# A change to a kernel

A Trainium2 kernel in raw Bass. Each change is traced through the code before it is run; then its result is given, and at the end why.

## The inputs

From the reference program:

~~~python
kernel_name = 'mk_perceiver_d2_seqx_r4_c92b39'
~~~

The reference program's inputs, by name, type and shape:

~~~text
x: float32 [64, 64, 256]
ctx_1024: float32 [64, 256, 256]
mask_Bx1xSxS2_ik1: int32 [64, 1, 64, 256]
L0_xattn_Wq: float32 [256, 1024]
L0_xattn_Wk: float32 [256, 1024]
L0_xattn_Wv: float32 [256, 1024]
L0_xattn_Wo: float32 [1024, 256]
L0_attn_wq: float32 [256, 256]
L0_attn_bq: float32 [256]
L0_attn_wk: float32 [256, 256]
L0_attn_bk: float32 [256]
L0_attn_wv: float32 [256, 256]
L0_attn_bv: float32 [256]
L0_attn_wo: float32 [256, 256]
L0_attn_bo: float32 [256]
L0_ffn_norm1_w: float32 [256]
L0_ffn_w1: float32 [1024, 256]
L0_ffn_act_scale: float32 [1]
L0_ffn_act_bias: float32 [1]
L0_ffn_norm2_w: float32 [1024]
L0_ffn_w2: float32 [256, 1024]
L1_xattn_Wv: float32 [16, 16]
L1_xattn_Wk: float32 [16, 16]
L1_xattn_Wq: float32 [16, 16]
L1_xattn_Wo: float32 [256, 256]
L1_xattn_bo: float32 [256]
L1_attn_Wq: float32 [256, 256]
L1_attn_bq: float32 [256]
L1_attn_Wk: float32 [256, 256]
L1_attn_bk: float32 [256]
L1_attn_Wv: float32 [256, 256]
L1_attn_bv: float32 [256]
L1_attn_Wo: float32 [256, 256]
L1_attn_bo: float32 [256]
L1_ffn_gate_w: bfloat16 [32, 256]
L1_ffn_bias: float32 [32]
L1_ffn_W1: bfloat16 [32, 256, 128]
L1_ffn_W3: bfloat16 [32, 256, 128]
L1_ffn_W2: bfloat16 [32, 128, 256]
L1_ffn_sw1: bfloat16 [128, 256]
L1_ffn_sw3: bfloat16 [128, 256]
L1_ffn_sw2: bfloat16 [256, 128]
~~~

## The kernel

This version passes the check below. Parts that the changes do not touch are left out, as marked.

~~~python
from contextlib import ExitStack
import numpy as np
import concourse.bass as bass
from concourse import mybir
F32 = mybir.dt.float32
BF16 = mybir.dt.bfloat16
I32 = mybir.dt.int32
U32 = mybir.dt.uint32
ALU = mybir.AluOpType
ACT = mybir.ActivationFunctionType
AX = mybir.AxisListType
P = 128
S = 64
D = 256
DC = D // P
CTX = 256
KC = CTX // P
H = 16
PAIRS = H // 2
DH = 64
HD = D // H
FF = 1024
E = 32
TOPK = 4
EI = 128
CAP = 2 * (2 * 512) * TOPK // E
EPS = 1e-5
MAGIC = 12582912.0
# ... lines 29 to 32 left out
class Tile:
    def __init__(self, c, i=None):
        self.c, self.i = c, i
        self.par = c % 2
    def back(self, n):
        return Tile(self.c - n, self.i)
    @property
    def exists(self):
        return self.i is not None or self.c >= 0
    def count(self, per_tile, k):
        v = self.c * per_tile + k
        return v if self.i is None else self.i * (2 * per_tile) + v
    def loads(self):
        v = 16 * (self.c // 2 + 1)
        return v if self.i is None else self.i * 16 + v
    def landed(self, n):
        return self.loads() * n if self.i is None else self.i * (16 * n) + 16 * n * (self.c // 2 + 1)
    def row(self):
        return self.c if self.i is None else self.i * 2 + self.c
class Chain:
    def __init__(self, sem, steps):
        self.sem, self.index, n = sem, {}, 0
# ... lines 55 to 64 left out
        self.sem, self.per_tile = sem, per_tile
# ... lines 66 to 83 left out
N_STAGES = ["a_ln", "a_nx"]
A_STAGES = (["a_xt", "a_q"] + [("a_qp", c, g) for c in range(DC) for g in range(2)]
# ... lines 86 to 90 left out
B_STAGES = ["b_ln", "b_nx", "b_xt", "b_qkv", "b_ro", "b_qkt", "b_s", "b_tr", "b_av", "b_aot", "b_wo",
            "f_ln", "f_nx", "f_q1", "f_q2", "f_xt", "f_up", "f_w", "f_q3", "f_q4", "f_q5", "f_ht", "f_down"]
D_STAGES = (["d_ln", "d_nx", "d_xt", "d_g", ("d_s", 0)]
# ... lines 94 to 97 left out
C_STAGES = ["c_ln", "c_nx", "c_xt", "c_qkv", "c_km", "c_s", "c_tr", "c_av", "c_aot", "c_wo",
# ... lines 99 to 105 left out
STAGE_NAMES = {s[0] if isinstance(s, tuple) else s for s in N_STAGES + A_STAGES + B_STAGES + D_STAGES + C_STAGES}
# ... lines 107 to 109 left out
    for name, stages in streams.items():
# ... lines 111 to 119 left out
def build(nc, a):
    TILES = a["x"].shape[0] // P
    assert TILES % 2 == 0 and TILES >= 10
    ctx = ExitStack()
    with ctx:
        def sb(name, shape, dt=F32):
            return ctx.enter_context(nc.sbuf_tensor(name, shape, dt))
        def sem(name):
            return ctx.enter_context(nc.semaphore(name))
        def scratch(name, shape, dt=F32):
            return nc.dram_tensor(name, shape, dt, kind="Internal").ap()
        expert_in = scratch("expert_in", (E * CAP, D))
        places = scratch("places", (E * CAP, 2), I32)
        out_odd = scratch("out_odd", (TILES * P + CAP, D))
        psS = ctx.enter_context(nc.psum_tensor("psS", [P, 512], F32))
        psW = ctx.enter_context(nc.psum_tensor("psW", [P, 512], F32))
        psSW = [psS, psW]
        psB = ctx.enter_context(nc.psum_tensor("psB", [P, 2, 512], F32))
        psD = ctx.enter_context(nc.psum_tensor("psD", [P, 2, 512], F32))
        psC = ctx.enter_context(nc.psum_tensor("psC", [P, 2, 512], F32))
        class Area:
            def __init__(self, buffer):
                self.buffer, self.at = buffer, 0
            def cut(self, *shape, dt=F32):
# ... lines 144 to 151 left out
                return piece.rearrange(f"p ({' '.join(dims)}) -> p {' '.join(dims)}",
                                       **{k: v for k, v in zip(dims, shape)})
        qk = sb("qk", [P, DC, 2, H, S])
        raw = qk[:].rearrange("p c b h s -> p (c b h s)")
        area_c = sb("area_c", [P, 2048])
        cx = sb("cx", [P, 2, 2 * KC, D])
# ... lines 158 to 166 stand in the diff
            once.append((t, src))
            return t
        def spread(v, n):
# ... lines 170 to 176 stand in the diff
        rope_cos = const("rope_cos", [P, HD], a["c_rope_cos"])
        rope_sin = const("rope_sin", [P, HD], a["c_rope_sin"])
# ... lines 179 to 186 stand in the diff
        wqkv_b = sb("wqkv_b", [P, DC, 3 * D])
        for n, k in enumerate("qkv"):
            once.append((wqkv_b[:, :, n * D:(n + 1) * D], chunked(a["L0_attn_w" + k])))
            if k != "v":
                once.append((bqkv[:, n * D:(n + 1) * D], spread(a["L0_attn_b" + k], D)))
# ... lines 192 to 197 left out
        woT_x = const_for_setup([DC, D], chunked(a["L1_xattn_WoT"]))
# ... lines 199 to 212 left out
        gate_bf = const_for_setup([DC, E], chunked(a["L1_ffn_gate_wT"]), BF16)
        sw13_bf = setup.cut(DC, 2 * EI, dt=BF16)
        once.append((sw13_bf[:, :, 0:EI], chunked(a["L1_ffn_sw1T"])))
        once.append((sw13_bf[:, :, EI:2 * EI], chunked(a["L1_ffn_sw3T"])))
        sw2_bf = const_for_setup([D], a["L1_ffn_sw2T"], BF16)
        diag = setup.cut(3, P)
        diag_loads = [(diag[HD * h:HD * h + HD, n, HD * h:HD * h + HD], a["L1_xattn_W" + k])
                      for n, k in enumerate("qkv") for h in range(P // HD)]
        identb = sb("identb", [P, P], BF16)
        beforeb = sb("beforeb", [P, P], BF16)
        onesb = sb("onesb", [P, P], BF16)
        ones = sb("ones", [P, P])
        neg_half = sb("neg_half", [P, 1])
        carrier = sb("carrier", [P, 2])
        up_w = sb("up_w", [P, DC, FF], BF16)
        down_w = sb("down_w", [P, FF // P, D], BF16)
        wsum = sb("wsum", [P, 2])
        wmean = sb("wmean", [P, 2])
        wscale = sb("wscale", [P, 2])
        wdeq = sb("wdeq", [P, 2])
        gx = sb("gx", [P, P])
        vo = sb("vo", [P, DC, D])
        gate_w = sb("gate_w", [P, DC, E])
        sw13 = sb("sw13", [P, DC, 2 * EI])
        sw2 = sb("sw2", [P, D])
        xa = sb("xa", [P, 2, D])
# ... lines 239 to 241 left out
        qT = prTA[:].rearrange("p u k n -> p (u k n)").rearrange("p (j n) -> p j n", j=PAIRS)
        oT = qT
        prA = sb("prA", [P, 2, 2, CTX])
# ... lines 245 to 252 stand in the diff
        qkB = sb("qkB", [P, 2 * D])
        vB = sb("vB", [P, PAIRS, 2 * HD + 1])
        qTB = sb("kTB", [P, DC, P])
# ... lines 256 to 258 left out
        hid = sb("hid", [P, FF])
# ... lines 260 to 300 left out
        seen = sb("seen", [P, E], BF16)
        rt = sb("rt", [P, 8, TOPK])
        token = const("token", [P, 1], a["c_token"])
        row_meta = sb("row_meta", [P, 2, TOPK, 2], I32)
# ... lines 305 to 310 stand in the diff
        in_x = [sem(f"in_x{n}") for n in range(2)]
        in_cx = [sem(f"in_cx{n}") for n in range(2)]
        in_mask, in_cxD = sem("in_mask"), sem("in_cxD")
        out_part = [sem(f"out_part{n}") for n in range(2)]
        scattered = [sem(f"scattered{n}") for n in range(2)]
        late = Area(raw)
        ex_x, ex_y = late.cut(2, KC, D), late.cut(2, KC, D)
        ex_xT, ex_h = late.cut(2, DC, CAP), late.cut(2, 2, CAP)
        late = Area(cx[:].rearrange("p u k d -> p (u k d)"))
        ex_w13, ex_w2 = late.cut(2, DC, 2 * EI, dt=BF16), late.cut(2, D, dt=BF16)
        ex_meta = late.cut(E * KC, 2, dt=I32)
        late = Area(cxT[:].rearrange("p u c b k -> p (u c b k)"))
# ... lines 323 to 329 left out
        front = Chain(sem("front"), NORM + QKV_A)
# ... lines 331 to 361 left out
        ex_down_ps, ex_rows = Signal(sem("ex_down_ps"), 1), Signal(sem("ex_rows"), 1)
        ex_added = [sem(f"ex_added{n}") for n in range(ADDERS)]
        block = ctx.enter_context(nc.Block())
# ... lines 365 to 371 stand in the diff
                    tile = t.back(behind)
                    if name in stages and tile.exists and (tile.i is not None or tile.c < TILES):
                        stages[name](tile, *args)
                if extra is not None:
# ... lines 376 to 381 stand in the diff
            for c in range(TILES - 2, TILES + 5):
                body(Tile(c))
        def unit(u):
            return u // 4, u // 2 % 2, u % 2
        def skewed(eng, *parts):
            for c in range(E + max(lag for _, lag in parts)):
                for f, lag in parts:
                    x = Tile(c - lag)
                    if 0 <= x.c < E:
# ... lines 391 to 396 stand in the diff
            for dst, src in diag_loads:
                sp.dma_start(dst, src).then_inc(s_diag, 16)
# ... lines 399 to 413 stand in the diff
                    sp.wait_ge(mask_ready.sem, mask_ready.at(t.back(1), 0))
                for half in range(2):
                    sp.dma_start(mask[S * half:S * half + S], a["mask"][samples].rearrange("b q k -> q b k")
                                 ).then_inc(in_mask, 16)
                if t.back(1).exists:
                    sp.wait_ge(m_mixed_ps.sem, m_mixed_ps.at(t.back(1), QUADS - 1))
                sp.dma_start(cxD[:], a["ctx"][samples].rearrange("b (k p) d -> p (b k) d", p=P)).then_inc(in_cxD, 16)
# ... lines 421 to 423 left out
            def store(t):
                sp.wait_ge(route.sem, route.at(t, "put"))
                sp.dma_start(a["out"][bass.ts(t.row(), P), :], part[:, t.par, :]).then_inc(out_part[t.par], 16)
            def load_weights(e):
                p = e.par
                if e.back(2).exists:
                    sp.wait_ge(ex_weights.sem, ex_weights.at(e.back(2), 0))
                sp.dma_start(ex_w13[:, p, :, 0:EI], a["L1_ffn_W1"][bass.ts(e.c, D), :].rearrange("(c p) n -> p c n", p=P)
                             ).then_inc(ex_w_in[p], 16)
                sp.dma_start(ex_w13[:, p, :, EI:], a["L1_ffn_W3"][bass.ts(e.c, D), :].rearrange("(c p) n -> p c n", p=P)
# ... lines 434 to 440 stand in the diff
                    load_masked(masked_tile)
                if stored.exists and (t.i is not None or stored.c < TILES):
                    store(stored)
                if t.i is None and t.c == TILES + 1:
# ... lines 445 to 452 stand in the diff
                sp.wait_ge(scattered[p], 16 * 2 * TOPK * (TILES // 2))
            def load_rows(e):
                p = e.par
                if e.back(2).exists:
                    sp.wait_ge(ex_xT_ps.sem, ex_xT_ps.at(e.back(2), 0))
                sp.dma_start(ex_x[:, p], expert_in[bass.ts(e.c, CAP), :].rearrange("(k p) d -> p k d", p=P)
                             ).then_inc(ex_in[p], 16)
            def load_meta(n):
                rows = 8 * KC
                sp.dma_start(ex_meta[:, n * rows:(n + 1) * rows, :],
                             places[bass.ts(n, rows * P), :].rearrange("(g p) t -> p g t", p=P)).then_inc(ex_meta_in, 16)
# ... lines 464 to 470 left out
            for n in range(ADDERS):
                sp.wait_ge(ex_added[n], 16 * KC * (E // ADDERS))
            def load_sum(n):
                q = n % 4
                if n >= 4:
                    sp.wait_ge(sum_stored[q], 16 * (n // 4))
# ... lines 477 to 481 left out
            for q in range(4):
                sp.wait_ge(sum_stored[q], 16 * (TILES // 4 // 4))
        @block.tensor
# ... lines 485 to 501 stand in the diff
                return ins
            def project(out, lhsT, rhs):
                for c in range(DC):
# ... lines 505 to 510 stand in the diff
                turn(psW[:, 0:D], xnA[:]).then_inc(front.sem, 1)
            def a_q(t):
                pe.wait_ge(front.sem, front.at(t, "xnT"))
                for j in range(PAIRS):
# ... lines 515 to 525 left out
            def a_s(t, u):
                b, quarter = divmod(u, 4)
                if u == 0:
                    pe.wait_ge(front.sem, front.at(t, "qk3"))
                    pe.wait_ge(in_cx[t.par], t.landed(3))
# ... lines 531 to 547 left out
            def a_z(t, u):
                b = u // 4
                pe.wait_ge(probsT.sem, probsT.at(t, u))
                for c in range(DC):
                    for kc in range(KC):
                        ins = mm(psW[:, c * 2 * P:(c + 1) * 2 * P], cx[:, t.par, b * KC + kc, c * P:(c + 1) * P],
# ... lines 554 to 559 stand in the diff
                    j = h // 2
                    for c in range(DC):
                        ins = mm(psSW[j // 4][rows, (j % 4) * P:(j % 4 + 1) * P], wv[:, c, h * DH:(h + 1) * DH],
# ... lines 563 to 622 left out
                pe.wait_ge(rope.sem, rope.at(t, "heads"))
                turn(psB[:, 0, 0:D], aoB[:]).then_inc(rope.sem, 1)
            def b_wo(t):
# ... lines 626 to 631 stand in the diff
                    ins = pe.transpose(out[:, c * P:(c + 1) * P], hq[:, c * P:(c + 1) * P], identb[:])
                ins.then_inc(ffn.sem, 1)
            def f_up(t):
# ... lines 635 to 650 left out
            def d_xt(t):
# ... lines 652 to 654 left out
                turn(psD[:, 0, 0:D], xnD[:]).then_inc(masked.sem, 1)
# ... lines 656 to 696 left out
            def d_o(t):
                pe.wait_ge(masked_out.sem, masked_out.at(t, "headsT"))
                project(psD[:, 0, 0:D], aoTD, vo).then_inc(masked_out.sem, 1)
            def c_xt(t):
# ... lines 701 to 703 left out
                turn(psC[:, 0, 0:D], xnC[:]).then_inc(alib.sem, 1)
            def c_qkv(t):
# ... lines 706 to 710 left out
                values_both(psC[:, 1, :], xnTC, w_c).then_inc(alib.sem, 1)
            def c_s(t):
                pe.wait_ge(alib.sem, alib.at(t, "spread"))
                scores_small(psC, qTC, kBC).then_inc(alib.sem, 1)
            def c_tr(t):
                pe.wait_ge(alib.sem, alib.at(t, "exp"))
                probs_turn(psC, prC).then_inc(alib.sem, 1)
            def c_av(t):
                pe.wait_ge(alib.sem, alib.at(t, "pT"))
                values_small(psC, prTC, vC).then_inc(alib.sem, 1)
            def c_aot(t):
                pe.wait_ge(alib.sem, alib.at(t, "heads"))
                turn(psC[:, 0, 0:D], aoC[:]).then_inc(alib.sem, 1)
            def c_wo(t):
                pe.wait_ge(alib.sem, alib.at(t, "headsT"))
                project(psC[:, 1, 0:D], aoTC, wo_c).then_inc(alib.sem, 1)
            def m_xt(t):
# ... lines 728 to 733 stand in the diff
                project(psC[:, 1, 0:E], xnTC, gate_w).then_inc(route.sem, 1)
            def m_out(t):
                pe.wait_ge(route.sem, route.at(t, "gates"))
# ... lines 737 to 743 stand in the diff
                for c in range(DC):
                    for k in range(KC):
                        ins = pe.transpose(psB[:, p, (2 * c + k) * P:(2 * c + k + 1) * P],
                                           ex_x[:, p, k, c * P:(c + 1) * P], ident[:])
# ... lines 748 to 757 left out
            def expert_down(e):
                p = e.par
                pe.wait_ge(ex_act.sem, ex_act.at(e, "h"))
                for k in range(KC):
                    ins = mm(psC[:, p, k * D:(k + 1) * D], ex_h[:, p, 1, k * P:(k + 1) * P], ex_w2f[:, p, :], True, True)
                ins.then_inc(ex_down_ps.sem, 1)
            skewed(pe, (expert_turn, 0), (expert_up, 1), (expert_down, 2))
# ... lines 765 to 778 stand in the diff
            def a_q(t):
                act.wait_ge(front.sem, front.at(t, "qT_ps"))
# ... lines 781 to 786 stand in the diff
            def a_s(t, u):
                act.wait_ge(neg_max.sem, neg_max.at(t, u))
                for k in range(2):
                    ins = act.activation(prA[:, u % 2, k, :], psS[:, k * CTX:(k + 1) * CTX], ACT.Exp,
# ... lines 791 to 797 left out
            def a_tr(t, u):
# ... lines 799 to 801 left out
                copy(prTA[:, u % 2].rearrange("p k n -> p (k n)"), psW[:]).then_inc(probsT.sem, 1)
            def a_z(t, u):
                b, quarter = divmod(u, 4)
                act.wait_ge(mixed_ps.sem, mixed_ps.at(t, u))
                copy(qk[:, :, b, 4 * quarter:4 * quarter + 4, :],
                     psW[:].rearrange("p (c h s) -> p c h s", c=DC, h=4)).then_inc(mixed.sem, 1)
            def a_v(t):
                act.wait_ge(tail.sem, tail.at(t, "v_ps"))
                copy(oT[:, 0:4, :].rearrange("p j n -> p (j n)"), psS[:]).then_inc(tail.sem, 1)
# ... lines 811 to 866 left out
            def d_tr(t, u):
                g = u % 2
                act.wait_ge(m_probsT_ps.sem, m_probsT_ps.at(t, u))
                copy(prTD[:, g].rearrange("p s k n -> p (s k n)"), psD[:, g, :]).then_inc(m_probsT.sem, 1)
            def d_av(t, v):
                act.wait_ge(m_mixed_ps.sem, m_mixed_ps.at(t, v))
                copy(zD[:, v].rearrange("p h s -> p (h s)"), psD[:, 0, 0:P]).then_inc(m_mixed.sem, 1)
            def c_xt(t):
                act.wait_ge(alib.sem, alib.at(t, "xnT_ps"))
                copy(flat(xnTC), psC[:, 0, 0:D]).then_inc(alib.sem, 1)
# ... lines 877 to 885 left out
            def c_tr(t):
                act.wait_ge(alib.sem, alib.at(t, "pT_ps"))
                copy(prTC[:, 0].rearrange("p c n -> p (c n)"), psC[:, 0, :]).then_inc(alib.sem, 1)
            def c_aot(t):
                act.wait_ge(alib.sem, alib.at(t, "headsT_ps"))
                copy(flat(aoTC), psC[:, 0, 0:D]).then_inc(alib.sem, 1)
            def m_xt(t):
                act.wait_ge(route.sem, route.at(t, "xnT_ps"))
                copy(flat(xnTC), psC[:, 0, 0:D]).then_inc(route.sem, 1)
            def m_gu(t):
# ... lines 896 to 902 stand in the diff
                copy(flat(ex_xT[:, p]), psB[:, p, :]).then_inc(ex_xT_in.sem, 1)
            def expert_up(e):
                p = e.par
                act.wait_ge(ex_up_ps.sem, ex_up_ps.at(e, 0))
                act.activation(ex_h[:, p, 0, :], psSW[p][:, 0:CAP], ACT.Exp, scale=-1.0).then_inc(ex_exp.sem, 1)
            def expert_down(e):
                p = e.par
                if e.c == 0:
                    act.wait_ge(ex_meta_in, 16 * (E // 8))
# ... lines 912 to 924 left out
        def _(pool):
            below_last, bound = pool.to_reg(E * CAP - 2), pool.alloc_register("bound")
            below_spare = pool.to_reg(TILES * P + CAP - 2)
# ... lines 928 to 939 stand in the diff
                    pool.tensor_tensor(st[:, at + 1:at + 2], st[:, at:at + 1], neg_half[:], ALU.pow).then_inc(chain.sem, 1)
                return stage
            a_ln, b_ln, d_ln = rstd(front, stA), rstd(rope, stB), rstd(masked, stD)
# ... lines 943 to 945 left out
            def b_qkv(t):
# ... lines 947 to 950 left out
                for n in range(2):
                    pool.tensor_tensor(r[:, :, n, :], q[:, :, 1 - n, :],
                                       sin[:, n, :].unsqueeze(1).broadcast_to([P, 2 * H, HD // 2]), ALU.mult).then_inc(rope.sem, 1)
# ... lines 954 to 960 left out
            def d_sp(t):
                pool.wait_ge(masked_out.sem, masked_out.at(t, "inverse"))
                pool.tensor_tensor(inv_spread, smD[:, 2].unsqueeze(3).broadcast_to([P, 4, QUADS, S]),
                                   stacked[:].unsqueeze(1).unsqueeze(1).broadcast_to([P, 4, QUADS, S]), ALU.mult
# ... lines 965 to 971 stand in the diff
                for k in range(TOPK):
                    for table, src in ((expert_in, xnM[:, t.par, :]), (places, row_meta[:, t.par, k, :])):
                        pool.indirect_dma_start(
                            out=table, out_offset=bass.IndirectOffsetOnAxis(ap=put[:, t.par, k:k + 1].bitcast(U32), axis=0),
                            in_=src, in_offset=None, bounds_check=bound, oob_is_err=False,
                        ).then_inc(scattered[t.par], 16)
            run(pool, {k: v for k, v in locals().items() if k in STAGE_NAMES})
            for p in range(2):
                pool.wait_ge(out_part[p], 16 * (TILES // 2))
            for p in range(2):
                pool.wait_ge(scattered[p], 16 * 2 * TOPK * (TILES // 2))
            pool.wait_ge(s_tables, 16 * (2 + TILES * P // CAP + 1))
            pool.reg_add(bound, below_spare, 1)
            def expert_add(e):
                p = e.par
                if e.c == 0:
                    pool.wait_ge(ex_meta_in, 16 * (E // 8))
# ... lines 989 to 998 left out
        @block.vector
        def _(dve):
            def carry():
# ... lines 1002 to 1029 stand in the diff
                    dve.bn_stats(st[:, 0:6], src(t)).then_inc(chain.sem, 1)
                    dve.wait_ge(chain.sem, chain.at(t, "stats"))
                    carry()
                    dve.bn_aggr(st[:, 6:8], st[:, 0:6]).then_inc(chain.sem, 1)
                    dve.wait_ge(chain.sem, chain.at(t, "mean"))
                    dve.tensor_scalar(st[:, 8:9], st[:, 7:8], EPS, None, ALU.add).then_inc(chain.sem, 1)
                def normalised(t):
                    dve.wait_ge(chain.sem, chain.at(t, "rstd"))
                    dve.tensor_scalar(out(t), src(t), st[:, 6:7], st[:, 9:10], ALU.subtract, ALU.mult).then_inc(chain.sem, 1)
                return statistics, normalised
            def a_ready(t):
                dve.wait_ge(in_x[t.par], t.loads())
# ... lines 1042 to 1046 left out
            def a_qp(t, c, g):
                dve.wait_ge(front.sem, front.at(t, f"qk_ps{2 * c + g}"))
                dve.tensor_copy(qk[:, c, :, 8 * g + 1:8 * g + 8:2, :].rearrange("p b h s -> p h b s"),
                                psW[:].rearrange("p (h b s) -> p h b s", h=4, b=2)).then_inc(front.sem, 1)
# ... lines 1051 to 1054 left out
            def a_n(t, u):
                dve.wait_ge(exp_done.sem, exp_done.at(t, u))
                dve.reciprocal(smA[:, u % 2, 2, :], smA[:, u % 2, 1, :]).then_inc(inv_sum.sem, 1)
# ... lines 1058 to 1080 left out
            def heads_small(chain, t, ps, sm, out):
                dve.wait_ge(chain.sem, chain.at(t, "out_ps"))
                mixed_values = ps[:, :, 0:PAIRS * (2 * HD + 1)].rearrange("p n (j e) -> p n j e", j=PAIRS)
                dve.reciprocal(sm[:, 1, :].rearrange("p (n j) -> p n j", n=2), mixed_values[:, :, :, 2 * HD]).then_inc(chain.sem, 1)
                dve.wait_ge(chain.sem, chain.at(t, "inverse"))
                for b in range(2):
                    rows = slice(S * b, S * b + S)
                    dve.tensor_tensor(out[rows, :].rearrange("p (j n e) -> p n j e", n=2, e=HD),
                                      mixed_values[rows, :, :, b * HD:(b + 1) * HD],
                                      sm[rows, 1, :].rearrange("p (n j) -> p n j", n=2).unsqueeze(3).broadcast_to([S, 2, PAIRS, HD]),
                                      ALU.mult).then_inc(chain.sem, 1)
            def add_out(chain, t, ps, x, bias, out):
                dve.wait_ge(chain.sem, chain.at(t, "proj_ps"))
                dve.tensor_tensor(out, ps, x, ALU.add).then_inc(chain.sem, 1)
                dve.wait_ge(chain.sem, chain.at(t, "added"))
                dve.tensor_tensor(out, out, bias[:], ALU.add).then_inc(chain.sem, 1)
# ... lines 1097 to 1100 left out
            def biased_values(out, ps, bias):
                return dve.tensor_tensor(out[:, :, 0:2 * HD].rearrange("p j (b e) -> p b j e", b=2),
                                         ps.rearrange("p (b j e) -> p b j e", b=2, e=HD),
                                         bias[:].rearrange("p (j e) -> p j e", e=HD).unsqueeze(1).broadcast_to([P, 2, PAIRS, HD]),
                                         ALU.add)
# ... lines 1106 to 1113 stand in the diff
                dve.wait_ge(rope.sem, rope.at(t, "qkv"))
                dve.tensor_tensor(qcos.rearrange("p (h e) -> p h e", e=HD), qkB[:].rearrange("p (h e) -> p h e", e=HD),
                                  rope_cos[:].unsqueeze(1).broadcast_to([P, 2 * H, HD]), ALU.mult).then_inc(rope.sem, 1)
            def b_ro(t):
                dve.wait_ge(rope.sem, rope.at(t, "turned"))
                dve.tensor_tensor(qkB[:], qcos, rot, ALU.add).then_inc(rope.sem, 1)
# ... lines 1120 to 1132 left out
            def peak(t, tag, before_, g, n):
                dve.wait_ge(ffn.sem, ffn.at(t, before_))
                dve.tensor_scalar(col(17), col(16), 1.0 / n, 1e-8, ALU.mult, ALU.add).then_inc(ffn.sem, 1)
                dve.tensor_reduce(col(19), g, AX.X, ALU.max, apply_absolute_value=True).then_inc(ffn.sem, 1)
            def quantise(t, tag, g, n, w):
                dve.wait_ge(ffn.sem, ffn.at(t, tag + "rstd"))
                dve.tensor_scalar(col(20), col(19), col(18), EPS, ALU.mult, ALU.max).then_inc(ffn.sem, 1)
                dve.wait_ge(ffn.sem, ffn.at(t, tag + "guarded"))
                dve.reciprocal(col(21), col(20)).then_inc(ffn.sem, 1)
# ... lines 1142 to 1262 left out
            def m_g3(t):
# ... lines 1264 to 1268 left out
                dve.tensor_reduce(rt[:, 0, :], hot2[:], AX.X, ALU.add).then_inc(route.sem, 1)
                dve.wait_ge(route.sem, route.at(t, "weight"))
                dve.tensor_reduce(rt[:, 1, 0:1], rt[:, 0, :], AX.X, ALU.add).then_inc(route.sem, 1)
# ... lines 1272 to 1274 left out
                dve.reciprocal(rt[:, 1, 2:3], rt[:, 1, 1:2]).then_inc(route.sem, 1)
                dve.wait_ge(route.sem, route.at(t, "over_total"))
                dve.tensor_scalar(rt[:, 2, :], rt[:, 0, :], rt[:, 1, 2:3], None, ALU.mult).then_inc(route.sem, 1)
            def m_out(t):
                p = t.par
                dve.wait_ge(route.sem, route.at(t, "pos_ps"))
                dve.tensor_tensor(hot2[:], hot[:], psC[:, 1, 0:E].unsqueeze(1).broadcast_to([P, TOPK, E]), ALU.mult).then_inc(route.sem, 1)
                dve.tensor_tensor(part[:, p, :], psC[:, 0, 0:D], xc_of(t), ALU.add).then_inc(route.sem, 1)
                dve.wait_ge(route.sem, route.at(t, "hot_pos"))
                dve.tensor_reduce(rt[:, 3, :], hot2[:], AX.X, ALU.add).then_inc(route.sem, 1)
            def m_put(t):
                p = t.par
                dve.wait_ge(route.sem, route.at(t, "pos"))
                dve.tensor_tensor(seen[:], seen[:], sel[:], ALU.add).then_inc(route.sem, 1)
                dve.tensor_scalar(rt[:, 4, :], rt[:, 3, :], float(CAP), None, ALU.is_lt).then_inc(route.sem, 1)
                dve.tensor_scalar(rt[:, 5, :], rt[:, 3, :], float(CAP), FAR, ALU.is_ge, ALU.mult).then_inc(route.sem, 1)
                dve.tensor_scalar(rt[:, 6, :], topf[:, 0:TOPK], float(CAP), None, ALU.mult).then_inc(route.sem, 1)
                dve.tensor_scalar(row_meta[:, p, :, 0], topf[:, 0:TOPK], 0.0, token[:, 0:1], ALU.mult, ALU.add).then_inc(route.sem, 1)
                dve.wait_ge(route.sem, route.at(t, "limits"))
                dve.tensor_tensor(row_meta[:, p, :, 1].bitcast(F32), rt[:, 2, :], rt[:, 4, :], ALU.mult).then_inc(route.sem, 1)
                dve.tensor_tensor(rt[:, 7, :], rt[:, 6, :], rt[:, 5, :], ALU.add).then_inc(route.sem, 1)
# ... lines 1296 to 1302 stand in the diff
                if e.back(2).exists:
                    dve.wait_ge(ex_down_ps.sem, ex_down_ps.at(e.back(2), 0))
                dve.tensor_copy(ex_w2f[:, p, :], ex_w2[:, p, :])
                dve.tensor_copy(ex_w13f[:, p], ex_w13[:, p]).then_inc(ex_weights.sem, 1)
            def expert_up(e):
# ... lines 1308 to 1310 left out
                dve.tensor_scalar(h[:, 0, :], h[:, 0, :], 1.0, None, ALU.add).then_inc(ex_act.sem, 1)
                dve.wait_ge(ex_act.sem, ex_act.at(e, "plus1"))
                dve.reciprocal(h[:, 0, :], h[:, 0, :]).then_inc(ex_act.sem, 1)
                dve.wait_ge(ex_act.sem, ex_act.at(e, "inverse"))
                dve.tensor_tensor(h[:, 0, :], psSW[p][:, 0:CAP], h[:, 0, :], ALU.mult).then_inc(ex_act.sem, 1)
                dve.wait_ge(ex_act.sem, ex_act.at(e, "silu"))
                dve.tensor_tensor(h[:, 1, :], psSW[p][:, CAP:2 * CAP], h[:, 0, :], ALU.mult).then_inc(ex_act.sem, 1)
            skewed(dve, (expert_weights, 0), (expert_up, 1))
            for n in range(TILES // 4):
                dve.wait_ge(sum_loaded[n % 4], 32 * (n // 4 + 1))
                dve.tensor_tensor(sum_in[n % 4][:, 0], sum_in[n % 4][:, 0], sum_in[n % 4][:, 1], ALU.add).then_inc(sum_done, 1)
# ... lines 1322 to 1377 left out
~~~

## The check

Each version is built for the chip and then run in the instruction-level simulator with its race detector on. The run must end, and the outputs must be finite and agree with the reference within bounds. A version can fail by a data race, a semaphore race, a deadlock, NaN or inf, wrong values, a read of memory that it has not written, or a refusal by the build. The simulator fills memory that was never written with NaN and refuses most reads of bytes that still belong to an earlier tile.

## Change 1, to the kernel above

~~~diff
--- before.py
+++ after.py
@@ -158,9 +158,10 @@
         cxT = sb("cxT", [P, 2, DC, 2, CTX])
         setup = Area(area_c)
         once = []
-        def const(name, shape, src, dt=F32):
+        first, raw_loads = [], []
+        def const(name, shape, src, dt=F32, loads=once):
             t = sb(name, shape, dt)
-            once.append((t[:], src))
+            loads.append((t[:], src))
             return t
         def const_for_setup(shape, src, dt=F32):
             t = setup.cut(*shape, dt=dt)
@@ -170,7 +171,7 @@
             return v.rearrange("(a n) -> a n", a=1).broadcast_to([P, n])
         def chunked(w):
             return w.rearrange("(c p) n -> p c n", p=P)
-        ident = const("ident", [P, P], a["c_ident"])
+        ident = const("ident", [P, P], a["c_ident"], loads=first)
         head_mask = const("head_mask", [P, 4], a["c_head_mask"])
         before = const_for_setup([P], a["c_before"])
         expert_no = const("expert_no", [P, E], a["c_expert_no"])
@@ -179,8 +180,8 @@
         pick = const("pick", [P, 2, 32], a["c_pick"])
         stacked = const("stacked", [P, S], a["c_stacked"])
         alibi = const("alibi", [P, H * S], a["c_alibi"])
-        wq = const("wq", [P, DC, H * DH], chunked(a["L0_xattn_Wq"]))
-        wkT = const("wkT", [P, PAIRS, D], chunked(a["L0_xattn_WkT"]))
+        wq = const("wq", [P, DC, H * DH], chunked(a["L0_xattn_Wq"]), loads=first)
+        wkT = const("wkT", [P, PAIRS, D], chunked(a["L0_xattn_WkT"]), loads=first)
         wv = const("wv", [P, DC, H * DH], chunked(a["L0_xattn_Wv"]))
         wo = const("wo", [P, PAIRS, D], chunked(a["L0_xattn_Wo"]))
         bqkv = sb("bqkv", [P, 2 * D])
@@ -245,8 +246,8 @@
         smA = sb("smA", [P, 2, 3, 2])
         up_raw = raw[:, 0:DC * FF].rearrange("p (c n) -> p c n", c=DC)
         down_raw = raw[:, DC * FF:2 * DC * FF].rearrange("p (c n) -> p c n", n=D)
-        once.append((up_raw, chunked(a["L0_ffn_w1T"])))
-        once.append((down_raw, chunked(a["L0_ffn_w2T"])))
+        raw_loads.append((up_raw, chunked(a["L0_ffn_w1T"])))
+        raw_loads.append((down_raw, chunked(a["L0_ffn_w2T"])))
         xb = sb("xb", [P, 2, D])
         xnB, xnTB = sb("xnB", [P, D]), sb("xnTB", [P, DC, P])
         stB = sb("stB", [P, 32])
@@ -305,6 +306,7 @@
         put = sb("put", [P, 2, TOPK], I32)
         part = sb("part", [P, 2, D])
         s_once, s_diag, s_zero = sem("s_once"), sem("s_diag"), sem("s_zero")
+        s_first, s_raw = sem("s_first"), sem("s_raw")
         s_tables = sem("s_tables")
         s_setup_dve, s_setup_act = sem("s_setup_dve"), sem("s_setup_act")
         s_setup_pe, s_setup_pool = sem("s_setup_pe"), sem("s_setup_pool")
@@ -365,7 +367,7 @@
         ORDER = merged(N=N_STAGES, A=A_STAGES, B=B_STAGES, D=D_STAGES, C=C_STAGES)
         def added(e):
             return 16 * KC * (e.c // ADDERS + 1)
-        def run(eng, stages, extra=None):
+        def run(eng, stages, extra=None, early=None, late=None):
             def body(t):
                 for behind, stage in ORDER:
                     name, args = (stage[0], stage[1:]) if isinstance(stage, tuple) else (stage, ())
@@ -376,6 +378,10 @@
                     extra(t)
             for c in range(-1, 6):
                 body(Tile(c))
+                if c == -1 and early is not None:
+                    early()
+                if c == 0 and late is not None:
+                    late()
             with eng.Fori(0, (TILES - 8) // 2) as i:
                 body(Tile(6, i))
                 body(Tile(7, i))
@@ -391,6 +397,21 @@
                         f(x)
         @block.sync
         def _(sp):
+            def load_x(t):
+                sp.dma_start(xa[:, t.par, :], a["x"][bass.ts(t.row(), P), :]).then_inc(in_x[t.par], 16)
+            def load_context(t):
+                p = t.par
+                samples = bass.ts(t.row(), 2)
+                sp.dma_start(cx[:, p], a["ctx"][samples].rearrange("b (k p) d -> p (b k) d", p=P)).then_inc(in_cx[p], 16)
+                for b in range(2):
+                    sp.dma_start(cxT[:, p, :, b, :], a["ctxT"][t.row() * 2 + b].rearrange("(c p) k -> p c k", p=P)
+                                 ).then_inc(in_cx[p], 16)
+            load_x(Tile(0))
+            for dst, src in raw_loads:
+                sp.dma_start(dst, src).then_inc(s_raw, 16)
+            for dst, src in first:
+                sp.dma_start(dst, src).then_inc(s_first, 16)
+            load_context(Tile(0))
             for dst, src in once:
                 sp.dma_start(dst, src).then_inc(s_once, 16)
             sp.wait_ge(s_setup_pool, 2)
@@ -399,15 +420,10 @@
             sp.dma_start(places[:, :], a["c_places"]).then_inc(s_tables, 16)
             sp.dma_start(a["out"][TILES * P:, :], a["c_zero_rows"]).then_inc(s_tables, 16)
             def load(t):
-                p = t.par
-                samples = bass.ts(t.row(), 2)
                 if t.back(2).exists:
                     sp.wait_ge(tail.sem, tail.at(t.back(2), "x1"))
-                sp.dma_start(xa[:, p, :], a["x"][bass.ts(t.row(), P), :]).then_inc(in_x[p], 16)
-                sp.dma_start(cx[:, p], a["ctx"][samples].rearrange("b (k p) d -> p (b k) d", p=P)).then_inc(in_cx[p], 16)
-                for b in range(2):
-                    sp.dma_start(cxT[:, p, :, b, :], a["ctxT"][t.row() * 2 + b].rearrange("(c p) k -> p c k", p=P)
-                                 ).then_inc(in_cx[p], 16)
+                load_x(t)
+                load_context(t)
             def load_masked(t):
                 samples = bass.ts(t.row(), 2)
                 if t.back(1).exists:
@@ -434,7 +450,7 @@
                              ).then_inc(ex_w_in[p], 16)
                 sp.dma_start(ex_w2[:, p], a["L1_ffn_W2"][bass.ts(e.c, EI), :]).then_inc(ex_w_in[p], 16)
             def traffic(t):
-                if t.exists and (t.i is not None or t.c < TILES):
+                if t.exists and (t.i is not None or 1 <= t.c < TILES):
                     load(t)
                 masked_tile, stored = t.back(2), t.back(5)
                 if masked_tile.exists and (t.i is not None or masked_tile.c < TILES):
@@ -445,8 +461,11 @@
                     sp.wait_ge(tail.sem, tail.at(Tile(TILES - 1), "x1"))
                     load_weights(Tile(0))
                     load_weights(Tile(1))
-                if t.i is None and 1 <= t.c <= 5:
-                    for n in range(4 * (t.c - 1), min(4 * t.c, TILES * P // CAP + 1)):
+                if t.i is None and 1 <= t.c <= 2:
+                    for n in range(E // 2 * (t.c - 1), E // 2 * t.c):
+                        sp.dma_start(expert_in[bass.ts(n, CAP), :], a["c_zero_rows"]).then_inc(s_zero, 16)
+                if t.i is None and 3 <= t.c <= 4:
+                    for n in range(9 * (t.c - 3), min(9 * (t.c - 2), TILES * P // CAP + 1)):
                         sp.dma_start(out_odd[bass.ts(n, CAP), :], a["c_zero_rows"]).then_inc(s_tables, 16)
             run(sp, {}, traffic)
             for p in range(2):
@@ -485,17 +504,16 @@
         def _(pe):
             def mm(out, lhsT, rhs, first, last, **kw):
                 return pe.matmul(out, lhsT, rhs, start=first, stop=last, **kw)
-            pe.wait_ge(s_once, 16 * len(once))
-            pe.wait_ge(s_diag, 16 * len(diag_loads))
-            pe.wait_ge(s_setup_pool, 9)
+            pe.wait_ge(s_setup_pool, 8)
             pe.wait_ge(s_setup_dve, 2)
-            mm(psW[:, 0:2], ones[:], wsum[:], True, True)
-            mm(psW[:, P:2 * P], diag[:, 0, :], diag[:, 1, :], True, True).then_inc(s_setup_pe, 1)
-            for c in range(DC):
-                ins = mm(psS[:, c * D:(c + 1) * D], diag[:, 2, :], woT_x[:, c, :], True, True)
-            ins.then_inc(s_setup_pe, 1)
-            pe.wait_ge(s_setup_dve, 14)
-            pe.wait_ge(s_setup_act, 3)
+            mm(psD[:, 0, 0:2], ones[:], wsum[:], True, True).then_inc(s_setup_pe, 1)
+            def late():
+                pe.wait_ge(s_once, 16 * len(once))
+                pe.wait_ge(s_diag, 16 * len(diag_loads))
+                mm(psD[:, 1, 0:P], diag[:, 0, :], diag[:, 1, :], True, True).then_inc(s_setup_pe, 1)
+                for c in range(DC):
+                    ins = mm(psC[:, 0, c * D:(c + 1) * D], diag[:, 2, :], woT_x[:, c, :], True, True)
+                ins.then_inc(s_setup_pe, 1)
             def turn(out, src, n=DC):
                 for c in range(n):
                     ins = pe.transpose(out[:, c * P:(c + 1) * P], src[:, c * P:(c + 1) * P], ident[:])
@@ -505,6 +523,8 @@
                     ins = mm(out, lhsT[:, c, :], rhs[:, c, :], c == 0, c == DC - 1)
                 return ins
             def a_xt(t):
+                if t.i is None and t.c == 0:
+                    pe.wait_ge(s_first, 16 * len(first))
                 pe.wait_ge(front.sem, front.at(t, "xn"))
                 if t.back(1).exists:
                     pe.wait_ge(tail.sem, tail.at(t.back(1), "x1"))
@@ -554,6 +574,8 @@
                                  prTA[:, u % 2, kc, :], kc == 0, kc == KC - 1)
                 ins.then_inc(mixed_ps.sem, 1)
             def a_v(t):
+                if t.i is None and t.c == 0:
+                    pe.wait_ge(s_once, 16 * len(once))
                 pe.wait_ge(mixed.sem, mixed.at(t, UNITS - 1))
                 for h in range(H):
                     rows = slice(DH * (h % 2), DH * (h % 2) + DH)
@@ -626,6 +648,8 @@
                 pe.wait_ge(rope.sem, rope.at(t, "headsT"))
                 project(psB[:, 1, 0:D], aoTB, wo_b).then_inc(rope.sem, 1)
             def f_xt(t):
+                if t.i is None and t.c == 0:
+                    pe.wait_ge(s_setup_dve, 14)
                 pe.wait_ge(ffn.sem, ffn.at(t, "in_quant"))
                 out = psB[:, 0, :].bitcast(BF16)
                 for c in range(DC):
@@ -728,6 +752,8 @@
                 pe.wait_ge(route.sem, route.at(t, "xn"))
                 turn(psC[:, 0, 0:D], xnM[:, t.par, :]).then_inc(route.sem, 1)
             def m_gu(t):
+                if t.i is None and t.c == 0:
+                    pe.wait_ge(s_setup_act, 3)
                 pe.wait_ge(route.sem, route.at(t, "xnT"))
                 for n in range(2):
                     project(psC[:, 0, n * P:(n + 1) * P], sw13[:, :, n * P:(n + 1) * P], xnTC)
@@ -737,7 +763,7 @@
                 mm(psC[:, 1, 0:E], beforeb[:], sel[:], True, False)
                 mm(psC[:, 1, 0:E], onesb[:], seen[:], False, True)
                 mm(psC[:, 0, 0:D], shared[:, 1, :], sw2[:], True, True).then_inc(route.sem, 1)
-            run(pe, {k: v for k, v in locals().items() if k in STAGE_NAMES})
+            run(pe, {k: v for k, v in locals().items() if k in STAGE_NAMES}, late=late)
             def expert_turn(e):
                 p = e.par
                 pe.wait_ge(ex_in[p], e.loads())
@@ -765,14 +791,11 @@
         @block.scalar
         def _(act):
             copy = lambda out, in_: act.activation(out, in_, ACT.Copy)
-            act.wait_ge(s_once, 16 * len(once))
-            copy(gate_w[:], gate_bf).then_inc(s_setup_act, 1)
-            copy(sw13[:], sw13_bf).then_inc(s_setup_act, 1)
-            copy(sw2[:], sw2_bf).then_inc(s_setup_act, 1)
-            act.wait_ge(s_setup_pool, 4)
-            zero_rows = expert_in.rearrange("(n p r) d -> n p (r d)", p=P, r=4)
-            for n in range(E * CAP // (4 * P)):
-                act.dma_start(zero_rows[n], hid[:]).then_inc(s_zero, 16)
+            def late():
+                act.wait_ge(s_once, 16 * len(once))
+                copy(gate_w[:], gate_bf).then_inc(s_setup_act, 1)
+                copy(sw13[:], sw13_bf).then_inc(s_setup_act, 1)
+                copy(sw2[:], sw2_bf).then_inc(s_setup_act, 1)
             def a_xt(t):
                 act.wait_ge(front.sem, front.at(t, "xnT_ps"))
                 copy(xnTA[:].rearrange("p c n -> p (c n)"), psW[:, 0:D]).then_inc(front.sem, 1)
@@ -781,6 +804,8 @@
                 act.activation(qT[:, 0:4, :].rearrange("p j n -> p (j n)"), psS[:], ACT.Copy,
                                scale=DH ** -0.5).then_inc(front.sem, 1)
             def a_qp(t, c, g):
+                if t.i is None and t.c == 0 and (c, g) == (0, 0):
+                    act.wait_ge(s_setup_dve, 11)
                 act.wait_ge(front.sem, front.at(t, f"qk_ps{2 * c + g}"))
                 copy(qk[:, c, :, 8 * g:8 * g + 8:2, :].rearrange("p b h s -> p h b s"),
                      psS[:].rearrange("p (h b s) -> p h b s", h=4, b=2)).then_inc(front.sem, 1)
@@ -896,7 +921,7 @@
                 act.wait_ge(route.sem, route.at(t, "up_ps"))
                 act.activation(shared[:, 0, :], psC[:, 0, 0:P], ACT.Exp, scale=-1.0).then_inc(route.sem, 1)
                 act.activation(gl[:, 0, :], psC[:, 1, 0:E], ACT.Exp, scale=-1.0).then_inc(route.sem, 1)
-            run(act, {k: v for k, v in locals().items() if k in STAGE_NAMES})
+            run(act, {k: v for k, v in locals().items() if k in STAGE_NAMES}, late=late)
             def expert_turn(e):
                 p = e.par
                 act.wait_ge(ex_xT_ps.sem, ex_xT_ps.at(e, 0))
@@ -928,12 +953,12 @@
             pool.memset(diag, 0.0).then_inc(s_setup_pool, 1)
             pool.memset(seen[:], 0.0).then_inc(s_setup_pool, 1)
             pool.memset(neg_half[:], -0.5).then_inc(s_setup_pool, 1)
-            pool.memset(hid[:], 0.0).then_inc(s_setup_pool, 1)
             pool.memset(ones[:], 1.0).then_inc(s_setup_pool, 1)
             pool.memset(onesb[:], 1.0).then_inc(s_setup_pool, 1)
             pool.memset(stC[:], 0.0).then_inc(s_setup_pool, 1)
             pool.memset(vB[:, :, 2 * HD:], 1.0).then_inc(s_setup_pool, 1)
             pool.memset(vC[:, :, 2 * HD:], 1.0).then_inc(s_setup_pool, 1)
+            pool.wait_ge(s_setup_pool, 8)
             def rstd(chain, st, src="var", at=8):
                 def stage(t):
                     pool.wait_ge(chain.sem, chain.at(t, src))
@@ -965,7 +990,7 @@
                                    ).then_inc(masked_out.sem, 1)
             def m_put(t):
                 if t.i is None and t.c == 0:
-                    pool.wait_ge(s_zero, 16 * (E * CAP // (4 * P)))
+                    pool.wait_ge(s_zero, 16 * E)
                     pool.wait_ge(s_tables, 32)
                 pool.wait_ge(route.sem, route.at(t, "put"))
                 pool.reg_add(bound, below_last, 1)
@@ -1002,28 +1027,32 @@
                 dve.memset(carrier[:, 1:2], 0.0)
             def wide(x, n):
                 return x.unsqueeze(2).broadcast_to([P, x.shape[1], n])
-            dve.wait_ge(s_once, 16 * len(once))
-            dve.tensor_reduce(wsum[:, 0:1], raw[:, 0:DC * FF], AX.X, ALU.add, apply_absolute_value=True).then_inc(s_setup_dve, 1)
-            dve.tensor_reduce(wsum[:, 1:2], raw[:, DC * FF:2 * DC * FF], AX.X, ALU.add, apply_absolute_value=True).then_inc(s_setup_dve, 1)
-            dve.wait_ge(s_setup_pe, 2)
-            dve.tensor_scalar(wmean[:], psW[:, 0:2], 1.0 / (D * FF), EPS, ALU.mult, ALU.max).then_inc(s_setup_dve, 1)
-            dve.wait_ge(s_setup_dve, 3)
-            dve.reciprocal(wscale[:], wmean[:]).then_inc(s_setup_dve, 1)
-            dve.tensor_scalar(wdeq[:], wmean[:], 1.0 / 127.0, None, ALU.mult).then_inc(s_setup_dve, 1)
-            n = 5
-            for k, out in enumerate((up_w, down_w)):
-                w = raw[:, k * DC * FF:(k + 1) * DC * FF]
-                dve.wait_ge(s_setup_dve, n)
-                dve.tensor_scalar(w, w, wscale[:, k:k + 1], -1.0, ALU.mult, ALU.max).then_inc(s_setup_dve, 1)
-                dve.wait_ge(s_setup_dve, n + 1)
-                dve.tensor_scalar(w, w, 1.0, MAGIC, ALU.min, ALU.add).then_inc(s_setup_dve, 1)
-                dve.wait_ge(s_setup_dve, n + 2)
-                dve.tensor_scalar(out[:].rearrange("p c n -> p (c n)"), w, -MAGIC, None, ALU.add).then_inc(s_setup_dve, 1)
-                n += 3
-            dve.tensor_scalar(gx[:], psW[:, P:2 * P], -(D ** -0.5), None, ALU.mult)
-            dve.tensor_copy(vo[:].rearrange("p c n -> p (c n)"), psS[:])
-            dve.tensor_copy(identb[:], ident[:])
-            dve.tensor_copy(beforeb[:], before).then_inc(s_setup_dve, 3)
+            def early():
+                dve.wait_ge(s_raw, 16 * len(raw_loads))
+                for k in range(2):
+                    dve.tensor_reduce(wsum[:, k:k + 1], raw[:, k * DC * FF:(k + 1) * DC * FF], AX.X, ALU.add,
+                                      apply_absolute_value=True).then_inc(s_setup_dve, 1)
+                dve.wait_ge(s_setup_pe, 1)
+                dve.tensor_scalar(wmean[:], psD[:, 0, 0:2], 1.0 / (D * FF), EPS, ALU.mult, ALU.max).then_inc(s_setup_dve, 1)
+                dve.wait_ge(s_setup_dve, 3)
+                dve.reciprocal(wscale[:], wmean[:]).then_inc(s_setup_dve, 1)
+                dve.tensor_scalar(wdeq[:], wmean[:], 1.0 / 127.0, None, ALU.mult).then_inc(s_setup_dve, 1)
+                n = 5
+                for k, out in enumerate((up_w, down_w)):
+                    w = raw[:, k * DC * FF:(k + 1) * DC * FF]
+                    dve.wait_ge(s_setup_dve, n)
+                    dve.tensor_scalar(w, w, wscale[:, k:k + 1], -1.0, ALU.mult, ALU.max).then_inc(s_setup_dve, 1)
+                    dve.wait_ge(s_setup_dve, n + 1)
+                    dve.tensor_scalar(w, w, 1.0, MAGIC, ALU.min, ALU.add).then_inc(s_setup_dve, 1)
+                    dve.wait_ge(s_setup_dve, n + 2)
+                    dve.tensor_scalar(out[:].rearrange("p c n -> p (c n)"), w, -MAGIC, None, ALU.add).then_inc(s_setup_dve, 1)
+                    n += 3
+            def late():
+                dve.wait_ge(s_setup_pe, 3)
+                dve.tensor_scalar(gx[:], psD[:, 1, 0:P], -(D ** -0.5), None, ALU.mult)
+                dve.tensor_copy(vo[:].rearrange("p c n -> p (c n)"), psC[:, 0, :])
+                dve.tensor_copy(identb[:], ident[:])
+                dve.tensor_copy(beforeb[:], before).then_inc(s_setup_dve, 3)
             def norm(chain, st, src, out, source_ready):
                 def statistics(t):
                     source_ready(t)
@@ -1106,8 +1135,6 @@
             xb_of = lambda t: xb[:, t.par, :]
             b_ln, b_nx = norm(rope, stB, xb_of, lambda t: xnB[:], b_ready)
             def b_qkv(t):
-                if t.i is None and t.c == 0:
-                    dve.wait_ge(s_zero, 16 * (E * CAP // (4 * P)))
                 dve.wait_ge(rope.sem, rope.at(t, "qkv_ps"))
                 dve.tensor_tensor(qkB[:], psB[:, 0, :], bqkv[:, 0:2 * D], ALU.add).then_inc(rope.sem, 1)
                 biased_values(vB, psB[:, 1, 0:D], bv_b).then_inc(rope.sem, 1)
@@ -1296,7 +1323,7 @@
                 dve.tensor_scalar(token[:], token[:], float(P), None, ALU.add).then_inc(route.sem, 1)
                 dve.wait_ge(route.sem, route.at(t, "places"))
                 dve.tensor_tensor(put[:, p, :], rt[:, 7, :], rt[:, 3, :], ALU.add).then_inc(route.sem, 1)
-            run(dve, {k: v for k, v in locals().items() if k in STAGE_NAMES})
+            run(dve, {k: v for k, v in locals().items() if k in STAGE_NAMES}, early=early, late=late)
             def expert_weights(e):
                 p = e.par
                 dve.wait_ge(ex_w_in[p], 16 * 3 * (e.c // 2 + 1))
~~~

### Trace

1. The diff, hunk by hunk.
 - `const` takes a list. `ident`, `wq` and `wkT` go to `first`, the two `raw` pieces to `raw_loads`, with new semaphores `s_first` and `s_raw`.
 - `run` gains `early` (after body -1) and `late` (after body 0).
 - SP issues x of tile 0, raw, first, context of tile 0, then `once`. `load` starts at tile 1. SP also zeroes `expert_in`, and the `out_odd` zeroing is rescheduled.
 - PE setup moves from psW/psS to psD bank 0, psD bank 1 and psC bank 0. Waits appear in `a_xt`, `a_v`, `f_xt`, `m_gu`.
 - ACT drops the zero DMAs, its copies go to `late`, and `a_qp` waits for `s_setup_dve` 11.
 - Pool drops the `hid` memset, adds a self-wait of 8, and `m_put` waits `16 * E`.
 - DVE setup splits into `early` and `late`, and the `s_zero` wait in `b_qkv` goes.

2. Pool count. The remaining memsets are diag, seen, neg_half, ones, onesb, stC, vB, vC: 8. PE and Pool both wait for 8. SP's wait of 2 covers diag and seen, so the diag loads still follow the memset. Pool's `rstd` reads `neg_half` after its own wait of 8.

3. `s_setup_dve` count. `early` gives 2 reductions, wmean 3, wscale 4, wdeq 5, then 3 for each of two weights: 11. `late` adds 3: 14. Waits n = 5,6,7 and 8,9,10 match. ACT's 11 and the 14 in `f_xt` match. `s_setup_pe`: wsum matmul 1, gx matmul 2, vo matmuls 3; DVE waits 1 and 3.

4. Is there a cycle in start-up? DVE body(-1) normalises tile 0, needing `in_x[0]` (SP's first DMA) and Pool's rstd. Then `early` waits `s_raw` 32, reduces, and waits `s_setup_pe` 1. PE, before any stage, waits pool 8 and dve 2, then increments. Nothing in body(-1) on DVE needs PE for tile 0, as far as printed. This part runs through.

5. Is there a cycle around body 0? DVE may normalise tile 1 there and needs `in_x[1]`. SP issues `load(Tile(1))` in its own body 1. Before that it waits only for `s_setup_pool` 2, since extra(-1) and extra(0) issue nothing: `1 <= t.c` excludes 0, and the back(2) and back(5) tiles do not exist. `load(1)` has no back(2) wait. SP reaches it free of the compute engines. PE `late` waits for DMAs only, DVE `late` waits for PE `late`, and PE's body 0 needs only DMAs and others' body -1, body 0 or `early`. No cycle.

6. Does tile 0 load exactly once? `load_x(Tile(0))` and `load_context(Tile(0))` give `in_x[0]` 16 and `in_cx[0]` 48, equal to `loads()` and `landed(3)`. Tile 2 loads behind tail x1 of tile 0, as before.

7. `raw` aliases `qk`: who writes `qk` first? ACT's `a_qp(0,0)` waits 11, so all reads and writes of raw are complete. DVE's own `a_qp` has no explicit wait. The c=0 half is raw[0:2048], the up weights; the loop's second trip waited for 8, which covers its last read. The c=1 half is down: its last write is 10, which was waited for, and its last read is instruction 11. DVE's `a_qp(1, g)` waits `qk_ps2` or more. psS is a single bank drained by ACT's `a_qp`, so PE's later product should follow ACT's increment, after ACT's 11; the PE lines are left out. Here the hazard is write-after-read. No fault visible.

8. Which constants are read in body 0 before `s_once`? PE reads ident, wq, wkT behind `s_first` 48 in `a_xt`, the first PE stage. wv is read in `a_v`, behind the new wait, and wo after it. What DVE adds in the tail follows PE's tail increments, so the order is transitive. The score stages on ACT read PSUM and statistics. Some DVE lines of stage A are left out; their names (maximum, reciprocal) suggest no table, and nothing printed reads one.

9. Later constants. B's `bqkv`, `rope_cos` and Pool's sine follow PE increments made after `a_v`. `identb` is first read in `f_xt`, which waits 14. `gx`, `vo` and `beforeb` are used by D and M stages of tile 0, which start further behind (SP loads the masked tile at back(2)). Their inputs come from DVE stages after `late`, and PE has passed 14 in `f_xt`. `gate_w`, `sw13` and `sw2` are read from `m_gu` on, behind `s_setup_act` 3.

10. PSUM. psD bank 0 is written by the wsum matmul and read by DVE in `early`. The next writer is `d_xt`, which waits for a DVE increment issued after `early`. PE `late` writes psD bank 1 and psC bank 0, both unused by A and B. DVE reads them behind `s_setup_pe` 3; the next writers `d_*` and `c_xt` wait for later DVE work. The vo output is 2 x 256 fp32 = 2 KiB, one bank. Both start flags reset bits, and the two vo pieces do not accumulate. No bank meets two engines.

11. `area_c` is reused after setup. C-stage writers must follow PE `late` (woT_x, diag), ACT `late` and DVE `late` (before). The C chain of tile 0 passes through ACT, PE and DVE stages issued after their `late` calls, so this holds unless a left-out B buffer lives there; the printed B buffers are `sb` tensors.

12. Zeroing. `expert_in` has 32 blocks of CAP = 256; c=1 covers 0..15, c=2 covers 16..31. The total is 512 = `16 * E`, waited for before the first scatter. `c_zero_rows` has the row block already used for `out_odd`, with D columns. SP's c=1 and c=2 bodies do not depend on `m_put`. `out_odd`: 9 + 9 = 18 slots. Formerly 4 x 5 = 20; TILES must be a multiple of 16 for the sum loop, so at most 32, giving 17. Covered. The `s_tables` wait of 32 shares the semaphore with the `out_odd` DMAs. Earlier code issued them from c=1, now from c=3, so the overlap shrinks and does not grow.

13. `hid`: its memset, the ACT DMAs reading it and the DVE wait in `b_qkv` guarding them all leave together. ACT's wait for pool 4 served only them. Later uses write hid first.

14. Names. `first` is a parameter only inside `mm`; `a_xt` sees the list. `late` is local in each engine function, while the outer `late = Area(...)` stays in build. Two more semaphores are small against the 256 on the core, of which some are reserved.

15. Weighing. Counts agree, waits moved with their first readers, and no cycle appears. The riskiest new access is writing `qk` over the raw weights, closed by `act.wait_ge(s_setup_dve, 11)` together with the in-order DVE waits. The remaining doubt lies in left-out A stages. The forecast is a pass.

Verdict before the run: it passes the check (chance of passing: 82 in 100).

### Result

The version passed the check.

## Why change 1 passed

A near version failed with a data race:

~~~text
RaceCondition: Single-core race (core 0)
READ(neg_half) without proper synchronization with prior op WRITE(neg_half) which is Pool instruction #7, but this READ is only synchronized with Pool instructions through #4.
Prior Instruction I-8905 :  PL Memset out=[dt.float32@neg_half_set:[[1, 128], [1, 1]]] mode=Const constant=3204448256  update:S[s_setup_pool]++1
Current Instruction I-8912 :  PL TensorTensor wait:S[front]>=3 out=[dt.float32@stA_set+9:[[16, 128], [1, 1]]] in=[dt.float32@stA_set+8:[[16, 128], [1, 1]], dt.float32@neg_half_set:[[1, 128], [1, 1]]] op=AluOpType.pow  update:S[front]++1
~~~

From that version to this one:

~~~diff
--- before.py
+++ after.py
@@ -959,4 +959,5 @@
             pool.memset(vB[:, :, 2 * HD:], 1.0).then_inc(s_setup_pool, 1)
             pool.memset(vC[:, :, 2 * HD:], 1.0).then_inc(s_setup_pool, 1)
+            pool.wait_ge(s_setup_pool, 8)
             def rstd(chain, st, src="var", at=8):
                 def stage(t):
~~~

The weakest place is Pool's first read of `neg_half`. In the earlier kernel DVE ran `dve.wait_ge(s_setup_pe, 2)` before any normalisation, and PE reached that increment only after `pe.wait_ge(s_setup_pool, 9)`. So the increments on `front` that released Pool's `rstd` already implied all 9 memsets.

The change moves that DVE wait into `early`, which runs after body -1. Tile 0's statistics now need only `in_x[0]`, and x is issued before SP's `sp.wait_ge(s_setup_pool, 2)`. `front` therefore no longer carries the memset's completion.

The near version lacks only `pool.wait_ge(s_setup_pool, 8)`. Its message names that pair: the Memset writing `neg_half` with `S[s_setup_pool]++1`, and the TensorTensor that waits `S[front]>=3` and is synchronised with Pool only through #4, while the write is #7. The added line waits for all 8 remaining memsets.

The deciding rule is the checker's, shown by the message: Pool program order alone does not order this read after the write. The GPSIMD page warns only about partitions that a different core wrote; here the message is stricter. Whether a chip would read a stale value is not run.

The trace in hindsight. The forecast was right. Step 2 holds the deciding fact, that `rstd` reads `neg_half` after Pool's own wait of 8, but it does not say that the old path through PE and DVE had gone, and step 15 names `qk` over the raw weights as the riskiest access instead. Steps 7, 8, 10 and 11 rest partly on left-out lines, and step 8 guesses from stage names; the pass settles these for the simulator. Step 12 closes the `s_tables` wait of 32 by comparison with the earlier schedule. That semaphore also counts the `out_odd` DMAs; the run passed, but the chip is not run.

To carry over. When setup work moves behind the first stages, list each constant those stages read and find which wait orders its writer, since a removed wait on another engine may have protected a same-engine Pool read.
